# A change to a kernel

A Trainium2 kernel in raw Bass. Each change is traced through the code before it is run; then its result is given, and at the end why.

## The inputs

From the reference program:

~~~python
kernel_name = 'mk_gnn_resnorm_d2_gnn_r8_1b3ecb'
~~~

The reference program's inputs, by name, type and shape:

~~~text
x: float32 [6250, 256]
src: int32 [200000]
dst: int32 [200000]
edge_weight: float32 [200000]
node_vec: float32 [6250]
L0_gnn_gat_w: float32 [256, 256]
L0_gnn_gat_a_src: float32 [4, 64]
L0_gnn_gat_a_tgt: float32 [4, 64]
L0_gnn_gat_b: float32 [256]
L0_gnn_ln_local_g: float32 [256]
L0_gnn_ln_local_b: float32 [256]
L0_gnn_ln_global_g: float32 [256]
L0_gnn_ln_global_b: float32 [256]
L0_gnn_ln2_g: float32 [256]
L0_gnn_ln2_b: float32 [256]
L0_gnn_in_proj_w: float32 [512, 256]
L0_gnn_conv_w: float32 [256, 4]
L0_gnn_conv_b: float32 [256]
L0_gnn_x_proj_w: float32 [48, 256]
L0_gnn_dt_proj_w: float32 [256, 16]
L0_gnn_dt_proj_b: float32 [256]
L0_gnn_A_log: float32 [256, 16]
L0_gnn_D_param: float32 [256]
L0_gnn_out_proj_w: float32 [256, 256]
L0_gnn_wl: float32 [256, 256]
L0_gnn_wg: float32 [256, 256]
L0_gnn_ff1_w: float32 [512, 256]
L0_gnn_ff1_b: float32 [512]
L0_gnn_ff2_w: float32 [256, 512]
L0_gnn_ff2_b: float32 [256]
L1_gnn_W: float32 [256, 256]
L1_gnn_b: float32 [256]
L1_gnn_gamma: float32 [256]
L1_gnn_beta: float32 [256]
~~~

## The kernel

This version passes the check below. Parts that the changes do not touch are left out, as marked.

~~~python
from contextlib import ExitStack
import concourse.bass as bass
from concourse import mybir
F32 = mybir.dt.float32
BF16 = mybir.dt.bfloat16
I32 = mybir.dt.int32
ALU = mybir.AluOpType
ACT = mybir.ActivationFunctionType
AX = mybir.AxisListType
N, E, D = 6250, 200000, 256
HEADS, HD = 4, 64
TP = 125
TILES = N // TP
KB = 8
EP = 128
EDGES_SB = KB * EP
NSB = 4 * -(-E // (4 * EDGES_SB))
NOWHERE = 1 << 20
W = 48
NA = N + W + 6
LANE = 64
BOTH = LANE + W
ROW = D + HEADS
DSTATE, DCONV, DTR = 16, 4, 16
CH = 250
CT = CH // TP
NCH = N // CH
# ... lines 28 to 34 left out
        self.eng, self.sem, self.n = eng, sem, 0
# ... lines 36 to 47 left out
class Parts:
    def __init__(self, nc, stack, prefix):
        self.nc, self.stack, self.prefix, self.sems = nc, stack, prefix, []
    def sb(self, name, shape, dt=F32):
        return self.stack.enter_context(self.nc.sbuf_tensor(self.prefix + name, shape, dt))
    def ps(self, name, shape, dt=F32):
        return self.stack.enter_context(self.nc.psum_tensor(self.prefix + name, shape, dt))
    def sem(self, name):
        self.sems.append(self.nc.alloc_semaphore(self.prefix + name))
        return self.sems[-1]
    def close(self):
        self.nc.clear_and_free_semaphores(self.sems)
# ... lines 60 to 69 left out
def tables_block(nc, A, S, K):
    G = 5
    GN = G * TP
    with ExitStack() as stack:
        M = Parts(nc, stack, "tab_")
# ... lines 75 to 98 left out
        link_v, pad_ready, pad_out = M.sem("link_v"), M.sem("pad_ready"), M.sem("pad_out")
        PAIRS = TILES // G // 2
        with nc.Block() as block:
# ... lines 102 to 161 left out
            def _(act):
                act.wait_ge(vw_done, 1)
                act.wait_ge(weights_in, 48)
                act.copy(waug[:, :, D:], psw[:, :, :]).then_inc(vw_copied, 1)
                def step(i, first):
                    for par in range(2):
# ... lines 168 to 170 left out
                        for j in range(G):
                            act.wait_ge(proj_done, i * (2 * G) + par * G + j + 1)
                            act.copy(rows[:, par, j], psr[j][:, :]).then_inc(proj_copied, 1)
# ... lines 174 to 177 left out
            def _(v):
# ... lines 179 to 183 left out
                v.tensor_tensor(span[:, :], lowhigh[:, 1], lowhigh[:, 0], ALU.subtract).then_inc(span_ready, 1)
# ... lines 185 to 205 left out
def local_block(nc, A, S, K):
    SLOTS = 3
    HALF = KB // 2
# ... lines 209 to 212 left out
    RT = 5
# ... lines 214 to 219 left out
    def order():
        def whole(s):
            for part in ("score", "weigh", "sum"):
                yield part, s, 0
        yield "prepare", 0, 0
        s = 0
        for b in range(HBLOCKS):
            h = b * HPER
            yield "score", s, 0
            yield "count", h, 0
            yield "count", h + 1, 0
            yield "weigh", s, 0
            yield "count", h + 2, 0
            yield "count", h + 3, 0
            yield "sum", s, 0
            yield "count", h + 4, 0
            s += 1
        yield "degrees", 0, 0
# ... lines 238 to 245 stand in the diff
            yield "weigh", s, 0
# ... lines 247 to 256 stand in the diff
        assert len(rest) <= len(units)
        at = 0
        for j, (i, n) in enumerate(units):
            yield "unit", i, n
            while at < (j + 1) * len(rest) // len(units):
                yield rest[at]
                at += 1
    with ExitStack() as stack:
        M = Parts(nc, stack, "loc_")
        base = M.sb("base", [128, NSB])
# ... lines 267 to 269 left out
        pen = M.sb("pen", [EP, NSB, KB], BF16)
        rows = M.sb("rows", [EP, SLOTS, KB, ROW + 1])
        sel = M.sb("sel", [EP, 4, KB, W])
        dstrow = M.sb("dstrow", [BOTH, 2, HALF * EP], I32)
# ... lines 274 to 279 stand in the diff
        leaky = M.sb("leaky", [EP, 4, KB, HEADS])
        expo = M.sb("expo", [EP, KB, HEADS])
        masked = M.sb("masked", [EP, 4, KB, HEADS])
        emax = M.sb("emax", [EP, 4, KB, HEADS])
        emax1 = M.sb("emax1", [EP, 1])
        emaxall = M.sb("emaxall", [TP, EP])
        with ExitStack() as early:
            H = Parts(nc, early, "loc_")
# ... lines 288 to 303 left out
        with ExitStack() as early:
            H = Parts(nc, early, "loc_")
# ... lines 306 to 314 left out
            before = H.sb("before", [TP, TILES])
            smaller = H.sb("smaller", [TP, TILES, 2])
            xrows = H.sb("xrows", [TP, 2, RT, D])
# ... lines 318 to 326 left out
        a_neg = M.sb("a_neg", [128, 2, DSTATE])
        state = M.sb("state", [128, 2, DSTATE])
# ... lines 329 to 348 left out
        decay = M.sb("decay", [128, 2, 2, CH])
# ... lines 350 to 363 left out
        proj = psP[:, 0:2 * CH].rearrange("p (k n) -> p k n", k=2)
        sumY = psY[:, 0:2 * CH].rearrange("p (k n) -> p k n", k=2)
        drive = [bank[:, 0:2 * CH].rearrange("p (k n) -> p k n", k=2) for bank in psB]
        sems = lambda *names: (M.sem(n) for n in names)
        rows_in = [M.sem(f"rows_in{i}") for i in range(SLOTS)]
        dstrow_in = [M.sem(f"dstrow_in{i}") for i in range(2)]
        tscore_in = [M.sem(f"tscore_in{i}") for i in range(4)]
        smax_in, split_ready, split_out = sems("smax_in", "split_ready", "split_out")
        sel_ready, x_done, scored, w_ready, weighed, summed, copied, added = sems(
            "sel_ready", "x_done", "scored", "w_ready", "weighed", "summed", "copied", "added")
        srcs_in, oh_ready, oh_used, counted, counts_turned, hist_ready, hist_out = sems(
# ... lines 375 to 381 stand in the diff
        z_done, z_left, z_copied, zs_ready, conv_done, conv_left, tanh_ready, xc_ready = sems(
            "z_done", "z_left", "z_copied", "zs_ready", "conv_done", "conv_left", "tanh_ready", "xc_ready")
        dbc_done, part1_ready, rest1_ready, part2_ready, rest2_ready, parts_ready = sems(
            "dbc_done", "part1_ready", "rest1_ready", "part2_ready", "rest2_ready", "parts_ready")
        dt_done, dt_left, mag_ready, poly_ready, dt_ready, dtx_ready = sems(
            "dt_done", "dt_left", "mag_ready", "poly_ready", "dt_ready", "dtx_ready")
# ... lines 388 to 395 stand in the diff
        link_s, emax_ready, emax_out, emax_in = sems("link_s", "emax_ready", "emax_out", "emax_in")
        def rounds(eng, body):
            turns = eng.value_load(K.rounds[0:1, 0:1], min_val=1, max_val=-(-N // W))
            with eng.Fori(0, turns):
# ... lines 400 to 404 left out
        def stages(i):
            return (lambda lag: 0 <= i - lag < NCH), i - PROJECT, i - GATES, i - SCAN, i - LEAVE
        with nc.Block() as block:
            @block.sync
            def _(sp):
# ... lines 410 to 414 left out
                def dst_rows(s):
                    if s >= 2:
                        sp.wait_ge(sel_ready, s - 1)
                    for a in range(2):
                        first = s * EDGES_SB + a * HALF * EP
                        sp.dma_start(dstrow[a * LANE:a * LANE + W, s % 2], A.dst_sel[first:first + HALF * EP].partition_broadcast(W)
                                     ).then_inc(dstrow_in[s % 2], 16)
                def target_rows(s):
                    if s >= 4:
                        sp.wait_ge(x_done, s - 3)
                    at = sp.value_load(base_i[0:1, s:s + 1], min_val=0, max_val=N)
                    for a in range(2):
                        sp.dma_start(tscore[a * LANE:a * LANE + W, s % 4, a],
                                     S.stgt[bass.ds(at, W), :].rearrange("n (c g) -> n c g", c=SPLITS)).then_inc(tscore_in[s % 4], 16)
                def x_tiles(q):
                    sp.dma_start(xrows[:, q % 2], A.x[q * RT * TP:(q + 1) * RT * TP].rearrange("(t p) c -> p t c", p=TP)
                                 ).then_inc(xrows_in[q % 2], 16)
                def prepare():
# ... lines 433 to 451 left out
                    sp.wait_ge(hist_out, 16)
                    sp.dma_start(degrow[:, :], S.deg[0:N].rearrange("(t p) -> t p", p=TP)).then_inc(key_parts_in, 16)
                def key_rows():
                    sp.wait_ge(key_ready, 1)
# ... lines 456 to 464 stand in the diff
                        sp.dma_start(t[:, :, :], a.rearrange("(k p) n -> p k n", p=128)).then_inc(params_in, 16)
                    x_cols = A.x_wT.rearrange("(k p) n -> p k n", p=128)
                    sp.dma_start(x_w[:, :, 0:DTR], x_cols[:, :, 0:DTR]).then_inc(params_in, 16)
                    for at in (32, 64, 96):
                        sp.dma_start(x_w[:, :, at:at + BC], x_cols[:, :, DTR:DTR + BC]).then_inc(params_in, 16)
                    sp.dma_start(dt_w[:, :], A.dt_wT).then_inc(params_in, 16)
                    for t, a in ((conv_w, A.conv_w), (conv_b, A.conv_b), (dt_b, A.dt_b), (d_par, A.d_param), (a_log, A.a_log)):
                        sp.dma_start(t[:, :, :], a).then_inc(params_in, 16)
                def unit(i, n):
                    on, a, b, c, e = stages(i)
                    if n == 2 and on(PROJECT) and a + 1 < NCH:
# ... lines 476 to 480 left out
                def body():
                    for what, j, n in order():
                        if what == "prepare":
                            prepare()
                        elif what == "score" and j + 3 < NSB:
                            dst_rows(j + 3)
                            target_rows(j + 3)
                        elif what == "degrees":
# ... lines 489 to 499 stand in the diff
                    sp.wait_ge(arrived, 3)
                    sp.sem_inc(go["pool"], 1)
                    sp.wait_ge(pool_left, 1)
                    for sem in (*round_sems, arrived, pool_left):
# ... lines 504 to 512 left out
            def _(pool):
                pool.wait_ge(setup_in, 32)
                def gather(s):
                    if s >= SLOTS:
                        pool.wait_ge(summed, s - SLOTS + 1)
                    for k in range(KB):
                        pool.indirect_dma_start(rows[:, s % SLOTS, k, 0:ROW], None, S.proj,
                                                bass.IndirectOffsetOnAxis(ap=src[:, s * KB + k:s * KB + k + 1], axis=0)
                                                ).then_inc(rows_in[s % SLOTS], 16)
                def scatter(q):
                    pool.wait_ge(rank_ready, q + 1)
# ... lines 524 to 530 stand in the diff
                    if on(GATES) and n == 1:
                        pool.wait_ge(tanh_ready, b + 1)
                        if b >= 2:
                            pool.wait_ge(y_ready, b - 1)
                        pool.tensor_tensor(xc[:, slot], tanh[:, :, :], conv[:, :, :], ALU.mult).then_inc(xc_ready, 1)
                    if on(GATES) and n == 13:
                        pool.wait_ge(poly_ready, b + 1)
                        if b >= 2:
                            pool.wait_ge(decay_ready, (b - 1) * DSTATE)
                            pool.wait_ge(bx_ready, (b - 1) * DSTATE)
                        pool.tensor_tensor(dt[:, slot], series[:, :, :], pos[:, :, :], ALU.add).then_inc(dt_ready, 1)
                        pool.wait_ge(dt_ready, b + 1)
                        pool.tensor_tensor(dtx[:, slot], dt[:, slot], xc[:, slot], ALU.mult).then_inc(dtx_ready, 1)
                    if on(GATES) and n == 15:
# ... lines 545 to 547 left out
                        pool.tensor_tensor(zs[:, slot], tz[:, :, :], z[:, :, :], ALU.mult).then_inc(zs_ready, 1)
                def body():
                    for what, j, n in order():
                        if what == "prepare":
                            gather(0)
                            gather(1)
                        elif what == "score" and j + 2 < NSB:
                            gather(j + 2)
                        elif what == "rank" and j % RT == RT - 1:
                            scatter(j // RT)
                        elif what == "unit":
                            unit(j, n)
                    pool.wait_ge(zs_ready, NCH)
# ... lines 561 to 567 stand in the diff
                    pool.sem_inc(pool_left, 1)
                    pool.wait_ge(go["pool"], 2)
                    pool.sem_clear(go["pool"])
                rounds(pool, body)
            @block.tensor
            def _(pe):
                def exchange(s):
# ... lines 575 to 578 left out
                    if 0 <= s - JOINED:
                        b = s - JOINED
                        pe.wait_ge(copied, b + 1)
                        for half in range(2):
                            last = nc.tensor.matmul(psT[:, half * W:(half + 1) * W], part[:, b % 2, half * 128:(half + 1) * 128],
                                                    stack_id[:, :], start=True, stop=True)
                        last = nc.tensor.matmul(psT[0:HEADS + 1, 2 * W:3 * W], part[:, b % 2, D:], stack_id[:, :], start=True, stop=True)
                    if s + 1 < NSB:
                        b = s + 1
                        pe.wait_ge(sel_ready, b + 1)
# ... lines 589 to 593 left out
                    last.then_inc(x_done, 1)
# ... lines 595 to 611 left out
                def key_columns():
                    pe.wait_ge(key_ready, 1)
                    pe.wait_ge(hist_ready, 1)
                    nc.tensor.transpose(psP[0:TP, 0:TILES], keyrow[:, :], K.ident[0:TILES, 0:TILES]).then_inc(col_done, 1)
                def rank(t):
                    pe.wait_ge(strip_ready, t + 1)
                    if t % RT == RT - 1:
                        pe.wait_ge(rank_ready, t // RT + 1)
# ... lines 620 to 622 left out
                    last.then_inc(strip_summed, 1)
                def spread_b(c, n, slot):
                    if c * DSTATE + n >= 2:
                        pe.wait_ge(scanned, c * DSTATE + n - 1)
                    nc.tensor.matmul(drive[n % 2], pick[:, n:n + 1].to_broadcast([128, 128]),
                                     parts[:, slot].unsqueeze(1).to_broadcast([128, 2, CH]), start=True, stop=True).then_inc(b_done, 1)
                def spread_c(c, n, slot):
                    if c * DSTATE + n >= 1:
                        pe.wait_ge(hc_ready, c * DSTATE + n)
                    nc.tensor.matmul(psC[:, 0:CH], pick[:, DSTATE + n:DSTATE + n + 1].to_broadcast([128, 128]),
                                     parts[:, slot], start=True, stop=True).then_inc(c_done, 1)
                def sum_state(c, n):
                    pe.wait_ge(hc_ready, c * DSTATE + n + 1)
                    if n == 0 and c >= 1:
                        pe.wait_ge(y_left, c)
                    nc.tensor.matmul(sumY, K.ident[:, :], hc[:, n % 2], start=(n == 0), stop=(n == DSTATE - 1)).then_inc(y_summed, 1)
                def unit(i, n):
# ... lines 640 to 691 left out
                    if n == 10 and on(LEAVE):
                        if on(GATES):
                            pe.wait_ge(dt_left, b + 1)
                        else:
                            pe.wait_ge(z_left, NCH)
# ... lines 697 to 716 left out
                def body():
                    for what, j, n in order():
# ... lines 719 to 726 left out
                        elif what == "degrees":
                            degrees()
                        elif what == "keys":
                            key_columns()
                        elif what == "rank" and j < TILES - 1:
                            rank(j)
                        elif what == "unit":
                            unit(j, n)
                    pe.wait_ge(x_done, NSB + 3)
                    pe.wait_ge(out_done, NCH)
# ... lines 737 to 739 left out
            def _(act):
                def weights(s):
                    act.wait_ge(scored, s + 1)
                    if s >= 1:
# ... lines 744 to 749 stand in the diff
                        act.wait_ge(x_done, s + 2)
                    act.copy(part[:, s % 2], psA[:, 0:ROW + 1]).then_inc(copied, 1)
                def degrees():
                    act.wait_ge(oh_used, HSTEPS)
                    act.copy(counts[:, :], psh).then_inc(counted, 1)
                    act.wait_ge(counts_turned, 1)
                    act.copy(hist[:, :], psP[0:HI, 0:LO]).then_inc(hist_ready, 1)
                def key_columns():
                    act.wait_ge(col_done, 1)
# ... lines 759 to 778 stand in the diff
                        if on(PROJECT) and n == 3:
                            if a >= 1:
                                act.wait_ge(conv_done, a)
                                link(act.copy(xin[:, :, 0:DCONV - 1], xin[:, :, CH:]))
                            act.wait_ge(main_done, a + 1)
                            act.copy(xin[:, :, DCONV - 1:], proj).then_inc(main_copied, 1)
                        if on(PROJECT) and n == 5:
# ... lines 786 to 788 left out
                            for half in range(2):
                                act.activation(tanh[:, half], proj[:, half], ACT.Tanh, bias=conv_b[:, half])
                            for half in range(2):
                                last = act.activation(conv[:, half], proj[:, half], ACT.Identity, bias=conv_b[:, half])
                            last.then_inc(conv_left, 1)
                            act.wait_ge(conv_left, a + 1)
                            act.activation(tanh[:, :, :], tanh[:, :, :], ACT.Copy, bias=1.0).then_inc(tanh_ready, 1)
                        if on(GATES) and n == 7:
                            act.wait_ge(dbc_done, b + 1)
                            act.copy(dt_rows[:, :], proj[0:DTR, 0])
                            act.copy(parts[:, 1 - u], proj[:, 0]).then_inc(part1_ready, 1)
                        if on(GATES) and n == 8:
                            act.wait_ge(rest1_ready, b + 1)
                            act.copy(parts[64:128, 1 - u], rest[64:128, :]).then_inc(part2_ready, 1)
                        if on(GATES) and n == 9:
# ... lines 804 to 809 left out
                            for half in range(2):
                                act.activation(pos[:, half], proj[:, half], ACT.Relu, bias=dt_b[:, half])
                            act.activation(mag[:, :, :], mag[:, :, :], ACT.Exp, scale=-1.0).then_inc(dt_left, 1)
                            act.wait_ge(dt_left, b + 1)
                            act.activation(series[:, :, :], mag[:, :, :], ACT.Copy, scale=LOG1P[0]).then_inc(mag_ready, 1)
                        if on(GATES) and n == 10:
                            act.wait_ge(rest2_ready, b + 1)
                            act.copy(parts[96:128, 1 - u], rest[96:128, :]).then_inc(parts_ready, 1)
                        if on(LEAVE) and n == 11:
# ... lines 819 to 821 left out
                            act.copy(yrows[:, :, :], psO).then_inc(out_copied, 1)
                        if on(GATES) and n == 14:
                            act.wait_ge(z_done, b + 1)
                            if b >= 1:
                                act.wait_ge(zs_ready, b)
                            link(act.activation(tz[:, :, :], proj, ACT.Tanh, scale=0.5))
# ... lines 828 to 835 stand in the diff
                            degrees()
                        elif what == "keys":
                            key_columns()
                        elif what == "enter":
                            act.wait_ge(params_in, 16 * 12)
                            act.activation(a_neg[:, :, :], a_log[:, :, :], ACT.Exp).then_inc(a_ready, 1)
                        elif what == "unit":
                            unit(j, n)
                    act.wait_ge(copied, NSB)
                    act.wait_ge(out_copied, NCH)
                    act.wait_ge(z_copied, NCH)
# ... lines 847 to 849 left out
            def _(v):
# ... lines 851 to 853 left out
                v.memset(dstrow[:, :, :], -1)
# ... lines 855 to 857 left out
                v.tensor_tensor(stack_id[:, :], K.ident[0:BOTH, 0:W], K.ident[0:BOTH, LANE:BOTH], ALU.add)
                v.tensor_copy(pidx2[:, :], K.pidx[0:BOTH, :])
                setup(v.tensor_copy(base[:, :], K.low[:, :]))
                v.tensor_scalar(pidx2[LANE:BOTH, :], K.pidx[LANE:BOTH, :], float(LANE), None, ALU.subtract)
                v.tensor_copy(base_i[:, :], base[0:1, :])
                v.wait_ge(setup_in, 32)
                spread = lambda t: t.rearrange("p (n k) -> p n k", k=KB)
                setup(v.tensor_tensor(spread(rel[:, :]), spread(rel[:, :].bitcast(I32)), base[:, :].unsqueeze(2).to_broadcast([EP, NSB, KB]),
                                      ALU.subtract))
                v.sem_inc(setup_done, 1)
# ... lines 868 to 873 stand in the diff
                        link(v.tensor_tensor(limit[:, :, :], K.tgt[:, :, :], K.smax[0:TP, :].unsqueeze(1).to_broadcast([TP, TILES, HEADS]), ALU.add))
                        link(v.scalar_tensor_tensor(limit[:, :, :], limit[:, :, :], 0.2, limit[:, :, :], ALU.mult, ALU.max))
                        link(v.tensor_copy(both[:, :, 1], limit[:, :, :]))
                        now = both[:, :, :, :].rearrange("p t w h -> p t (w h)")
                        for c in range(SPLITS):
                            last = v.tensor_copy(split[:, :, c], now)
                            if c < SPLITS - 1:
                                link(last)
                                link(v.tensor_tensor(left[:, :, :], now, split[:, :, c], ALU.subtract))
# ... lines 883 to 886 left out
                        v.tensor_scalar(far[:, :], rel[:, :], 0.0, NEG / 4, ALU.is_lt, ALU.mult)
                        link(v.tensor_scalar(pen[:, :, :], spread(rel[:, :]), float(W - 1), NEG / 4, ALU.is_gt, ALU.mult))
                        link(v.tensor_tensor(pen[:, :, :], pen[:, :, :], spread(far[:, :]), ALU.add))
# ... lines 890 to 893 left out
                        v.tensor_copy(lo_b[:, :], lo[:, :])
                        link(v.tensor_copy(place[:, :, :], K.iota[0:TP, 0:LO].unsqueeze(2).to_broadcast([TP, LO, HC])))
                    def select(s):
                        if s >= 4:
# ... lines 898 to 908 stand in the diff
                        v.wait_ge(x_done, s + 1)
                        v.wait_ge(rows_in[s % SLOTS], 16 * KB * (s // SLOTS + 1))
                        link(v.tensor_tensor(halves(score[:, :, :]), halves(rows[:, s % SLOTS, :, D:ROW]), psb[:, :, :, 0], ALU.add))
                        link(v.scalar_tensor_tensor(leaky[:, b], score[:, :, :], 0.2, score[:, :, :], ALU.mult, ALU.max))
                        v.tensor_tensor(halves(expo[:, :, :]), halves(leaky[:, b]), psb[:, :, :, 1], ALU.subtract).then_inc(scored, 1)
# ... lines 914 to 917 left out
                    def weigh(s):
                        v.wait_ge(w_ready, s + 1)
                        there = rows[:, s % SLOTS, :, 0:D].rearrange("p k (h f) -> p k h f", h=HEADS)
                        v.tensor_tensor(there, there, psw[:, :, :].unsqueeze(3).to_broadcast([EP, KB, HEADS, HD]), ALU.mult).then_inc(weighed, 1)
                    def add_sums(s):
                        at = v.value_load(base_i[0:1, s:s + 1], min_val=0, max_val=N)
                        v.wait_ge(x_done, s + JOINED + 2)
                        there = K.acc[:, :, bass.ds(at, W)]
# ... lines 926 to 934 left out
                    def key_rows():
# ... lines 936 to 939 left out
                        link(v.tensor_scalar(before[:, :], K.iota[0:TP, 0:TILES], float(TP), None, ALU.mult))
                    def rank(t):
# ... lines 942 to 944 left out
                        if t >= 2:
                            v.wait_ge(strip_summed, t - 1)
# ... lines 947 to 949 left out
                        v.sem_inc(strip_ready, 1)
                        link(v.scalar_tensor_tensor(seen[:, t % 2, first:first + TP], keys[:, first:first + TP], key, tri[:, :],
                                                    ALU.is_equal, ALU.mult, accum_out=smaller[:, t, 1:2]))
                        if t % RT == RT - 1:
                            group = slice(t - RT + 1, t + 1)
                            link(v.tensor_reduce(total[:, :], smaller[:, group], axis=AX.X, op=ALU.add))
# ... lines 956 to 968 stand in the diff
                        v.wait_ge(init_ready, 1)
                        for half in range(2):
                            for k in range(DCONV):
                                v.tensor_scalar(taps[:, half, k], K.ident[:, :], conv_w[:, half, k:k + 1], None, ALU.mult)
                        v.wait_ge(a_ready, 1)
                        v.tensor_scalar(a_neg[:, :, :], a_neg[:, :, :], -1.0, None, ALU.mult).then_inc(init_ready, 1)
                        v.wait_ge(init_ready, 2)
                    def push(c, n, slot):
                        v.wait_ge(b_done, c * DSTATE + n + 1)
                        v.tensor_tensor(drive[n % 2], drive[n % 2], dtx[:, slot], ALU.mult).then_inc(bx_ready, 1)
                    def unit(i, n):
                        on, a, b, c, e = stages(i)
                        u = i % 2
                        at = c * DSTATE + n + 1
                        if on(SCAN):
# ... lines 984 to 986 left out
                            v.wait_ge(bx_ready, at)
                            v.wait_ge(decay_ready, at)
                            if at >= 3:
                                v.wait_ge(hc_ready, at - 2)
# ... lines 991 to 993 left out
                            last.then_inc(scanned, 1)
                            if n + 1 < DSTATE:
                                push(c, n + 1, u)
                        if n == 0 and on(LEAVE):
                            v.wait_ge(y_summed, (e + 1) * DSTATE)
# ... lines 999 to 1005 left out
                            v.tensor_tensor(y[:, :, :], y[:, :, :], zs[:, 1 - u], ALU.mult).then_inc(y_ready, 1)
                        if n == 7 and on(GATES):
                            v.wait_ge(part1_ready, b + 1)
                            v.tensor_tensor(rest[64:128, :], proj[64:128, 0], parts[64:128, 1 - u], ALU.subtract).then_inc(rest1_ready, 1)
                        if n == 9 and on(GATES):
                            v.wait_ge(part2_ready, b + 1)
                            v.tensor_tensor(rest[96:128, :], rest[96:128, :], parts[96:128, 1 - u], ALU.subtract).then_inc(rest2_ready, 1)
# ... lines 1013 to 1021 left out
                        if on(SCAN):
                            v.wait_ge(scanned, at)
                            v.wait_ge(c_done, at)
                            if at >= 3:
                                v.wait_ge(y_summed, at - 2)
                            v.tensor_tensor(hc[:, n % 2], h[:, n % 2], psC[:, 0:CH].unsqueeze(1).to_broadcast([128, 2, CH]), ALU.mult
                                            ).then_inc(hc_ready, 1)
                    for what, j, n in order():
                        if what == "prepare":
                            prepare()
                        elif what == "score":
# ... lines 1033 to 1035 left out
                        elif what == "weigh" and j < NSB:
                            weigh(j)
                        elif what == "sum" and j >= JOINED:
                            add_sums(j - JOINED)
                        elif what == "count":
                            count(j)
                        elif what == "keys":
# ... lines 1043 to 1048 stand in the diff
                            unit(j, n)
                    link(v.tensor_scalar(base[:, :], base[:, :], float(W), float(N), ALU.add, ALU.min))
                    v.tensor_scalar(rel[:, :], rel[:, :], float(W), None, ALU.subtract)
                    link(v.tensor_copy(base_i[:, :], base[0:1, :]))
# ... lines 1053 to 1058 left out
def gcn_pass(nc, A, S, K):
    SLOTS = 5
    with ExitStack() as stack:
        M = Parts(nc, stack, "gcn_")
        base = M.sb("base", [128, NSB])
# ... lines 1064 to 1072 left out
        rows_in = [M.sem(f"rows_in{i}") for i in range(SLOTS)]
        sel_ready, summed, copied, turned, added, link_v = (M.sem(n) for n in ("sel_ready", "summed", "copied", "turned", "added", "link_v"))
        queued = rows_in
        round_sems = [sem for sem in M.sems if sem not in queued]
# ... lines 1077 to 1086 left out
        with nc.Block() as block:
# ... lines 1088 to 1101 left out
            def _(pool):
                pool.wait_ge(setup_in, 32)
                def body():
                    for s in range(NSB):
                        if s >= SLOTS:
                            pool.wait_ge(summed, s - SLOTS + 1)
                        for k in range(KB):
                            pool.indirect_dma_start(rows[:, s % SLOTS, k, :], None, S.x1d,
                                                    bass.IndirectOffsetOnAxis(ap=src[:, s * KB + k:s * KB + k + 1], axis=0)
                                                    ).then_inc(rows_in[s % SLOTS], 16)
                    pool.wait_ge(go["pool"], 1)
                    for slot in range(SLOTS):
                        pool.wait_ge(rows_in[slot], 16 * KB * len(range(slot, NSB, SLOTS)))
                    pool.dma_reset()
                    for sem in queued:
# ... lines 1117 to 1122 left out
            def _(pe):
# ... lines 1124 to 1131 left out
                def body():
                    for s in range(NSB):
                        pe.wait_ge(sel_ready, s + 1)
                        pe.wait_ge(rows_in[s % SLOTS], 16 * KB * (s // SLOTS + 1))
# ... lines 1136 to 1148 left out
            def _(act):
                def body():
                    for s in range(NSB):
# ... lines 1152 to 1154 left out
                        act.copy(part[:, s % 2], psA[s % 2][:, 0:D]).then_inc(copied, 1)
# ... lines 1156 to 1159 left out
            def _(v):
# ... lines 1161 to 1167 left out
                spread = lambda t: t.rearrange("p (n k) -> p n k", k=KB)
                setup(v.tensor_tensor(spread(rel[:, :]), spread(rel[:, :].bitcast(I32)), base[:, :].unsqueeze(2).to_broadcast([EP, NSB, KB]),
                                      ALU.subtract))
                def body():
                    link = Link(v, link_v)
                    def select(s):
                        if s >= 4:
                            v.wait_ge(summed, s - 3)
                        v.tensor_tensor(sel[:, s % 4], spread(rel[:, :])[:, s].unsqueeze(2).to_broadcast([EP, KB, W]),
                                        K.iota[0:EP, 0:W].unsqueeze(1).to_broadcast([EP, KB, W]), ALU.is_equal).then_inc(sel_ready, 1)
                    def add_sums(s):
                        at = v.value_load(base_i[0:1, s:s + 1], min_val=0, max_val=N)
# ... lines 1180 to 1197 left out
def nodes_block(nc, A, S, K):
    G = 2
# ... lines 1200 to 1204 left out
    with ExitStack() as stack:
        M = Parts(nc, stack, "node_")
# ... lines 1207 to 1214 left out
        rank = M.sb("rank", [TP, 2, G], I32)
# ... lines 1216 to 1235 left out
        var, rstd, half, square = (M.sb(n, [TP, 5, G]) for n in ("var", "rstd", "half", "square"))
# ... lines 1237 to 1242 left out
        weights_in, rank_ready = (M.sem(n) for n in ("weights_in", "rank_ready"))
# ... lines 1244 to 1253 left out
        link_v, ticks = (M.sem(n) for n in ("link_v", "ticks"))
# ... lines 1255 to 1272 left out
        with nc.Block() as block:
# ... lines 1274 to 1302 left out
            def _(pool):
                def turn(i, u, on):
                    if on(ENTER):
                        if later(i, 2):
                            hold(pool, rows_used, i - 1)
                        pool.tensor_copy(rank[:, u % 2], K.rank[:, bass.ds(i * G, G)]).then_inc(rank_ready, 1)
                        hold(pool, rank_ready, i + 1)
                        for j in range(G):
                            pool.indirect_dma_start(ym[:, u % 2, j, :], None, S.ys,
                                                    bass.IndirectOffsetOnAxis(ap=rank[:, u % 2, j:j + 1], axis=0)).then_inc(ym_in[u % 2], 16)
# ... lines 1313 to 1373 left out
            def _(act):
                halves = lambda t: t.rearrange("p (k n) -> p k n", k=2)
                act.wait_ge(weights_in, 96)
                def slices(g, first):
# ... lines 1378 to 1380 left out
                    act.copy(denT[:, :], K.acc[0:HEADS + 1, 2, bass.ds(g * GN, GN)]).then_inc(slices_ready, 1)
                slices(0, True)
                def turn(i, u, on):
                    if on(LEAVE):
                        g = i - LEAVE
                        hold(act, x1_turned, g + 1)
                        act.copy(K.acc[:, 0:2, bass.ds(g * GN, GN)], halves(psT[:, 1, 0:2 * GN])).then_inc(x1_copied, 1)
# ... lines 1388 to 1393 left out
                    if on(ENTER):
# ... lines 1395 to 1397 left out
                        act.activation(eps_e[:, :, :], bound[:, u % 2], ACT.Exp, scale=-1.0, bias=K.emax[:, 0:1]).then_inc(eps_ready, 1)
                        if not (isinstance(i, int) and i + 1 >= GROUPS):
                            slices(i + 1, False)
                    if on(MIX):
# ... lines 1402 to 1405 left out
                        act.activation(gate[:, :, :], psG[:, :, 0:D], ACT.Tanh, scale=0.5).then_inc(gate_ready, 1)
                        act.wait_ge(h_turned, g + 1)
                        act.copy(hT[:, :, :], halves(psT[:, 0, 0:2 * GN])).then_inc(h_copied, 1)
                    if on(ENTER):
                        act.wait_ge(pre_ready, i + 1)
                        act.activation(pos[:, :, :], pre[:, :, :], ACT.Relu)
                        act.activation(low[:, :, :], low[:, :, :], ACT.Exp).then_inc(elu_ready, 1)
# ... lines 1413 to 1420 left out
            def _(v):
# ... lines 1422 to 1440 left out
                def turn(i, u, on):
# ... lines 1442 to 1473 left out
                    if on(ENTER):
# ... lines 1475 to 1479 left out
                        v.tensor_tensor(pre[:, :, :].rearrange("p j (h f) -> p j h f", h=HEADS),
                                        psR[:, :, 0:D].rearrange("p j (h f) -> p j h f", h=HEADS),
                                        den[:, :, :].unsqueeze(3).to_broadcast([TP, G, HEADS, HD]), ALU.mult).then_inc(rows_used, 1)
# ... lines 1483 to 1492 left out
                    if on(MIX):
# ... lines 1494 to 1499 left out
                        v.scalar_tensor_tensor(h[:, mix], h[:, mix], 0.5, ha[:, mix], ALU.mult, ALU.add).then_inc(h_ready, 1)
# ... lines 1501 to 1529 left out
def output_block(nc, A, S, K, out):
# ... lines 1531 to 1536 left out
    with ExitStack() as stack:
        M = Parts(nc, stack, "out_")
# ... lines 1539 to 1551 left out
        var, half, square = (M.sb(n, [128, 2]) for n in ("var", "half", "square"))
# ... lines 1553 to 1558 left out
        link_v, ticks = (M.sem(n) for n in ("link_v", "ticks"))
# ... lines 1560 to 1571 left out
        with nc.Block() as block:
# ... lines 1573 to 1619 left out
            def _(act):
                def bias(c, slot):
# ... lines 1622 to 1625 left out
                def relu(q, slot):
                    for n in range(GC):
# ... lines 1628 to 1630 left out
                        for k in range(2):
                            last = act.activation(act_o[:, (slot + n) % 2, k], o[:, k, bass.ds(c * CN, CN)], ACT.Relu,
                                                  scale=gain[:, k:k + 1], bias=shift[:, k:k + 1])
# ... lines 1634 to 1639 left out
            def _(v):
# ... lines 1641 to 1647 left out
                def scale(c, slot):
                    v.wait_ge(o_done, c + 1)
                    v.tensor_tensor(o[:, :, bass.ds(c * CN, CN)], psO[:, slot, :, 0:CN],
                                    dinv[:, bass.ds(c * CN, CN)].unsqueeze(1).to_broadcast([128, 2, CN]), ALU.mult).then_inc(scaled, 1)
# ... lines 1652 to 1662 left out
                v.tensor_tensor(shift[:, :], vec[:, 2], shift[:, :], ALU.subtract).then_inc(norm_ready, 1)
# ... lines 1664 to 1693 left out
def build(nc, A, out):
    S, K = Named(), Named()
    S.proj = nc.dram_tensor("proj_rows", (N, ROW), F32).ap()
    S.stgt = nc.dram_tensor("target_scores", (NA, SPLITS * 2 * HEADS), BF16).ap()
    S.bound = nc.dram_tensor("score_bounds", (N, HEADS), F32).ap()
    S.smax = nc.dram_tensor("source_maxima", (TP * HEADS,), F32).ap()
    S.low = nc.dram_tensor("window_lows", (NSB,), F32).ap()
    S.span = nc.dram_tensor("superblock_widths", (NSB,), F32).ap()
    S.deg = nc.dram_tensor("out_degrees", (NHIST,), F32).ap()
    S.key = nc.dram_tensor("keys", (N,), F32).ap()
    S.rank = nc.dram_tensor("ranks", (N,), I32).ap()
    S.xs = nc.dram_tensor("ordered_rows", (N, D), F32).ap()
    S.ys = nc.dram_tensor("mamba_rows", (N, D), F32).ap()
    S.x1 = nc.dram_tensor("x1_rows", (N, D), F32).ap()
    S.x1d = nc.dram_tensor("x1_scaled_rows", (N, D), F32).ap()
    S.dinv = nc.dram_tensor("degree_scales", (N,), F32).ap()
    S.emax = nc.dram_tensor("score_maxima", (EP,), F32).ap()
# ... lines 1711 to 1719 left out
        K.rank = P.sb("rank", [TP, TILES], I32)
# ... lines 1721 to 1775 left out
~~~

## The check

Each version is built for the chip and then run in the instruction-level simulator with its race detector on. The run must end, and the outputs must be finite and agree with the reference within bounds. A version can fail by a data race, a semaphore race, a deadlock, NaN or inf, wrong values, a read of memory that it has not written, or a refusal by the build. The simulator fills memory that was never written with NaN and refuses most reads of bytes that still belong to an earlier tile.

## Change 1, to the kernel above

~~~diff
--- before.py
+++ after.py
@@ -238,8 +238,10 @@
         yield from whole(s)
         yield "keys", 0, 0
         yield from whole(s + 1)
+        yield "spread", 0, 0
         yield from whole(s + 2)
-        s += 3
+        yield from whole(s + 3)
+        s += 4
         for t in range(0, TILES, 2):
             yield "score", s, 0
             yield "rank", t, 0
@@ -247,10 +249,12 @@
             yield "rank", t + 1, 0
             yield "sum", s, 0
             s += 1
-        yield "enter", 0, 0
         yield from whole(s)
         yield from whole(s + 1)
-        s += 2
+        yield "retire", 0, 0
+        yield from whole(s + 2)
+        yield "enter", 0, 0
+        s += 3
         rest = [part for q in range(s, NSB) for part in whole(q)]
         rest += [("weigh", NSB, 0), ("sum", NSB, 0), ("weigh", NSB + 1, 0), ("sum", NSB + 1, 0)]
         units = [(i, n) for i in range(TURNS) for n in range(DSTATE)]
@@ -274,6 +278,7 @@
         selT = M.sb("selT", [BOTH, 2, HALF * EP], BF16)
         tscore = M.sb("tscore", [BOTH, 4, 2, SPLITS, 2 * HEADS], BF16)
         pidx2 = M.sb("pidx2", [BOTH, 1])
+        away = M.sb("away", [BOTH, NSB])
         stack_id = M.sb("stack_id", [BOTH, W])
         part = M.sb("part", [BOTH, 2, ROW + 1])
         score = M.sb("score", [EP, KB, HEADS])
@@ -375,7 +380,8 @@
             "srcs_in", "oh_ready", "oh_used", "counted", "counts_turned", "hist_ready", "hist_out")
         key_parts_in, key_ready, key_out, keys_in, col_done, col_copied = sems(
             "key_parts_in", "key_ready", "key_out", "keys_in", "col_done", "col_copied")
-        strip_ready, strip_summed, rank_ready, scattered = sems("strip_ready", "strip_summed", "rank_ready", "scattered")
+        strip_ready, strip_summed, rank_ready = sems("strip_ready", "strip_summed", "rank_ready")
+        scattered = [M.sem(f"scattered{i}") for i in range(2)]
         xrows_in = [M.sem(f"xrows_in{i}") for i in range(2)]
         params_in, pad_ready, init_ready, a_ready = sems("params_in", "pad_ready", "init_ready", "a_ready")
         x_in, x_turned, xT_ready, main_done, main_copied = sems("x_in", "x_turned", "xT_ready", "main_done", "main_copied")
@@ -388,8 +394,8 @@
         decay_ready, b_done, c_done, bx_ready, scanned, hc_ready, y_summed = sems(
             "decay_ready", "b_done", "c_done", "bx_ready", "scanned", "hc_ready", "y_summed")
         y_left, y_ready, out_done, out_copied, stored = sems("y_left", "y_ready", "out_done", "out_copied", "stored")
-        link_v, link_a, shifted = sems("link_v", "link_a", "shifted")
-        queued = [*rows_in, scattered]
+        link_v, link_a, shifted, bias_ready = sems("link_v", "link_a", "shifted", "bias_ready")
+        queued = [*rows_in, *scattered]
         round_sems = [sem for sem in M.sems if sem not in queued]
         setup_in, setup_done, arrived, pool_left = sems("setup_in", "setup_done", "arrived", "pool_left")
         go = {e: M.sem(f"go_{e}") for e in ("pe", "act", "pool", "dve")}
@@ -456,9 +462,10 @@
                     sp.dma_start(S.key.rearrange("(t p) -> t p", p=TP), keyrow[:, :]).then_inc(key_out, 16)
                     x_tiles(0)
                     x_tiles(1)
+                def spread_keys():
                     sp.wait_ge(key_out, 16)
                     sp.dma_start(keys[:, :], S.key.partition_broadcast(TP)).then_inc(keys_in, 16)
-                def enter():
+                def retire():
                     sp.wait_ge(pad_ready, 1)
                     sp.dma_start(xr[:, :, :], rows_of(S.xs, 0)).then_inc(x_in, 16)
                     for t, a in ((in_w, A.in_wT), (out_w, A.out_wT)):
@@ -489,11 +496,13 @@
                             degrees()
                         elif what == "keys":
                             key_rows()
-                        elif what == "rank" and j % RT == RT - 1 and j // RT + 2 < TILES // RT:
-                            sp.wait_ge(scattered, 16 * (j + 1))
-                            x_tiles(j // RT + 2)
-                        elif what == "enter":
-                            enter()
+                        elif what == "spread":
+                            spread_keys()
+                        elif what == "rank" and j % RT == RT - 2 and 1 <= j // RT < TILES // RT - 1:
+                            sp.wait_ge(scattered[(j // RT - 1) % 2], 16 * RT * ((j // RT + 1) // 2))
+                            x_tiles(j // RT + 1)
+                        elif what == "retire":
+                            retire()
                         elif what == "unit":
                             unit(j, n)
                     sp.wait_ge(stored, 16 * NCH)
@@ -524,7 +533,7 @@
                     pool.wait_ge(xrows_in[q % 2], 16 * (q // 2 + 1))
                     for t in range(q * RT, (q + 1) * RT):
                         pool.indirect_dma_start(S.xs, bass.IndirectOffsetOnAxis(ap=K.rank[:, t:t + 1], axis=0),
-                                                xrows[:, q % 2, t % RT, :], None).then_inc(scattered, 16)
+                                                xrows[:, q % 2, t % RT, :], None).then_inc(scattered[q % 2], 16)
                 def unit(i, n):
                     on, a, b, c, e = stages(i)
                     slot = 1 - i % 2
@@ -561,7 +570,8 @@
                     pool.wait_ge(go["pool"], 1)
                     for slot in range(SLOTS):
                         pool.wait_ge(rows_in[slot], 16 * KB * len(range(slot, NSB, SLOTS)))
-                    pool.wait_ge(scattered, 16 * TILES)
+                    for slot in range(2):
+                        pool.wait_ge(scattered[slot], 8 * TILES)
                     pool.dma_reset()
                     for sem in queued:
                         pool.sem_clear(sem)
@@ -744,6 +754,15 @@
                         act.wait_ge(weighed, s)
                     act.activation(psw[:, :, :], expo[:, :, :], ACT.Exp)
                     act.activation(rows[:, s % SLOTS, :, D:ROW], expo[:, :, :], ACT.Exp).then_inc(w_ready, 1)
+                def select_rows(s, link):
+                    if s == 0:
+                        act.wait_ge(bias_ready, 1)
+                    act.wait_ge(dstrow_in[s % 2], 32 * (s // 2 + 1))
+                    if s >= 2:
+                        act.wait_ge(x_done, s - 1)
+                    off = dstrow[:, s % 2].bitcast(F32)
+                    link(act.activation(off, dstrow[:, s % 2], ACT.Abs, bias=away[:, s:s + 1]))
+                    act.activation(selT[:, s % 2], off, ACT.Relu, scale=-1.0, bias=1.0).then_inc(sel_ready, 1)
                 def copy_sums(s):
                     act.wait_ge(summed, s + 1)
                     if s >= 2:
@@ -759,20 +778,26 @@
                     act.copy(keycol[:, :], psP[0:TP, 0:TILES]).then_inc(col_copied, 1)
                 def body():
                     link = Link(act, link_a)
+                    def decays(at):
+                        c, n = divmod(at, DSTATE)
+                        if n == 0:
+                            act.wait_ge(dt_ready, c + 1)
+                        if at >= 2:
+                            act.wait_ge(scanned, at - 1)
+                            m = (at - 2) % DSTATE
+                            act.copy(state[:, :, m:m + 1], h[:, m % 2, :, CH - 1:CH])
+                        for half in range(2):
+                            last = act.activation(decay[:, n % 2, half], dt[:, c % 2, half], ACT.Exp, scale=a_neg[:, half, n:n + 1])
+                        last.then_inc(decay_ready, 1)
                     def unit(i, n):
                         on, a, b, c, e = stages(i)
                         u = i % 2
                         if on(SCAN):
                             at = c * DSTATE + n
-                            if n == 0:
-                                act.wait_ge(dt_ready, c + 1)
-                            if at >= 2:
-                                act.wait_ge(scanned, at - 1)
-                                m = (at - 2) % DSTATE
-                                act.copy(state[:, :, m:m + 1], h[:, m % 2, :, CH - 1:CH])
-                            for half in range(2):
-                                last = act.activation(decay[:, n % 2, half], dt[:, u, half], ACT.Exp, scale=a_neg[:, half, n:n + 1])
-                            last.then_inc(decay_ready, 1)
+                            if at == 0:
+                                decays(0)
+                            if at + 1 < NCH * DSTATE:
+                                decays(at + 1)
                         if on(PROJECT) and n == 1:
                             act.wait_ge(x_turned, a + 1)
                             act.copy(xT[:, u], proj).then_inc(xT_ready, 1)
@@ -828,8 +853,13 @@
                             act.activation(z[:, :, :], proj, ACT.Copy, scale=0.5).then_inc(z_left, 1)
                             act.activation(tz[:, :, :], tz[:, :, :], ACT.Copy, bias=1.0).then_inc(z_copied, 1)
                     for what, j, n in order():
-                        if what == "score":
+                        if what == "prepare":
+                            select_rows(0, link)
+                            select_rows(1, link)
+                        elif what == "score":
                             weights(j)
+                            if j + 2 < NSB:
+                                select_rows(j + 2, link)
                         elif what == "weigh" and 1 <= j <= NSB:
                             copy_sums(j - 1)
                         elif what == "degrees":
@@ -868,6 +898,7 @@
                 def body():
                     link = Link(v, link_v)
                     def prepare():
+                        v.tensor_scalar(away[:, :], base[0:BOTH, :], -1.0, pidx2[:, 0:1], ALU.mult, ALU.subtract).then_inc(bias_ready, 1)
                         v.wait_ge(smax_in, 16)
                         link(v.tensor_reduce(K.smax[:, :], smaxall[:, :].rearrange("p (q h) -> p h q", h=HEADS), axis=AX.X, op=ALU.max))
                         v.tensor_copy(both[:, :, 0], K.tgt[:, :, :])
@@ -898,11 +929,6 @@
                             v.wait_ge(summed, s - 3)
                         v.tensor_tensor(sel[:, s % 4], spread(rel[:, :])[:, s].unsqueeze(2).to_broadcast([EP, KB, W]),
                                         K.iota[0:EP, 0:W].unsqueeze(1).to_broadcast([EP, KB, W]), ALU.is_equal)
-                        v.wait_ge(dstrow_in[s % 2], 32 * (s // 2 + 1))
-                        if s >= 2:
-                            v.wait_ge(x_done, s - 1)
-                        v.tensor_scalar(selT[:, s % 2], dstrow[:, s % 2], base[0:BOTH, s:s + 1], pidx2[:, 0:1],
-                                        ALU.subtract, ALU.is_equal).then_inc(sel_ready, 1)
                     def scores(s):
                         b = s % 4
                         halves = lambda t: t.rearrange("p (a k) h -> p a k h", a=2)
@@ -956,13 +982,15 @@
                             link(v.tensor_tensor(total[:, :], total[:, :], before[:, group], ALU.add))
                             v.wait_ge(strip_summed, t)
                             v.tensor_tensor(K.rank[:, group], total[:, :], psC[0:TP, group], ALU.subtract).then_inc(rank_ready, 1)
-                    def enter():
-                        v.wait_ge(scattered, 16 * TILES)
+                    def retire():
+                        for slot in range(2):
+                            v.wait_ge(scattered[slot], 8 * TILES)
                         v.memset(x_w[:, :, :], 0.0).then_inc(pad_ready, 1)
                         v.memset(state[:, :, :], 0.0)
                         v.memset(xin[:, :, 0:DCONV - 1], 0.0)
                         link(v.tensor_tensor(rest[:, 0:BC], K.ident[:, 32:64], K.ident[:, 64:96], ALU.add))
                         v.tensor_tensor(pick[:, :], rest[:, 0:BC], K.ident[:, 96:128], ALU.add)
+                    def enter():
                         v.wait_ge(params_in, 16 * 12)
                         v.tensor_scalar(conv_w[:, :, :], conv_w[:, :, :], 0.5, None, ALU.mult)
                         v.tensor_scalar(conv_b[:, :, :], conv_b[:, :, :], 0.5, None, ALU.mult).then_inc(init_ready, 1)
@@ -1043,6 +1071,8 @@
                             key_rows()
                         elif what == "rank":
                             rank(j)
+                        elif what == "retire":
+                            retire()
                         elif what == "enter":
                             enter()
                         elif what == "unit":
~~~

### Trace

1. The hunks in order.
   - `order()`: adds "spread" and "retire", one more `whole` before the ranks, and moves "enter" later.
   - `away` [112, 196] fp32 is new.
   - `scattered` becomes two semaphores, listed in `queued`. `bias_ready` is new.
   - SP: `key_rows` is split into `key_rows` and `spread_keys`; `enter` is renamed `retire`; the x_tiles trigger moves.
   - Pool: increments `scattered[q % 2]` and has a new end wait.
   - ACT: `select_rows` writes dstrow and selT and increments sel_ready. `decays` runs one step ahead. The body is rewired.
   - DVE: `prepare` writes `away`; `select` loses its selT half and two waits; `enter` is split.

2. Bias arithmetic. `away` = base * -1 - pidx2, with pidx2 = p on the lower lanes and p - 64 from partition 64. Abs then gives |dst - base - p|, and Relu of 1 - off gives 1 on equality and 0 for any other integer. Targets stay below 6250 and NOWHERE is 2^20, so fp32 holds them exactly. The Trainium skill (ScalarE: Activation LUTs) gives func(scale*in + bias) with one rounding, and puts relu and abs in every set. The result matches the old is_equal.

3. What about partitions 48..63, which no DMA fills? `v.memset(dstrow[:, :, :], -1)` fills them once, and Abs now overwrites them in place with float bits. First use: |-1 - base - p| is at least 49, so Relu gives 0. At s+2 those bits are read as an int32: 49.0 is about 1.11e9, which stays near 1.1e9 after the bias. Its own bits read as about 1.3e9 next time. The value remains a large positive finite number, selT stays 0, and this also holds in later rounds.

4. Ordering of the in-place pair. Abs is linked on link_a before Relu reads `off`. `dst_rows(s)` waits `sel_ready, s - 1`, which select_rows(s-2) raises from Relu, the last reader. ACT waits `dstrow_in[s % 2]` at 32*(s//2+1): 32 at s=0, 64 at s=2, 3136 at s=194, two DMAs of 16 each time. The next pair on a slot starts only after sel_ready, so no later increment can fill the count. For selT[s%2], `x_done, s - 1` covers exchange(s-3), which handled b = s-2.

5. `away` before its first read: DVE writes it first in `prepare` with `bias_ready`, and ACT waits for 1 at s=0. Its inputs base and pidx2 precede setup links. bias_ready is allocated before `round_sems`, so it is cleared per round, and rewriting `away` next round follows the round handshake. Relu's `bias=1.0` is a constant on a function other than Copy; how the builder supplies it is not printed.

6. sel now has no increment of its own. Can PE read it too early? The sum matmul needs rows that `weigh(s)` scaled in place, with `.then_inc(weighed, 1)` on DVE after select(s). The skill calls the DVE queue strict FIFO, so weighed covers sel. PE's own sum wait is in left-out lines, but it must already cover those rows. Reuse of sel keeps `summed, s - 3`. If exchange's left-out lines relied on sel_ready to order DVE's psb reads, a race would appear. The old select(s) waited x_done s-1, which fits placement right after scores(s-2), so it would not have covered scores(s-1); a separate wait is the likely reading.

7. Deadlock over select_rows. ACT at score j does weights(j), then select_rows(j+2), needing x_done j+1, already implied by scored j+1. PE exchange(j) needs select_rows(j+1), issued at score j-1. SP dst_rows(j+3) needs sel_ready j+2, from select_rows(j+1), also at score j-1. At the start, ACT needs only bias_ready and the first two loads. The last call is j=193, giving s=195 and 196 increments. No cycle.

8. scattered arithmetic. RT=5 and TILES=50. The trigger is j=8,13,...,43, q=1..8. q=1 waits scattered[0] at 80 (scatter 0) then x_tiles(2); q=2 waits scattered[1] at 80; q=3 waits scattered[0] at 160; q=8 waits scattered[1] at 320, covering scatter(7), then x_tiles(9). Every xrows slot is free by then. scatter(q+1) cannot increment before its x_tiles. Final counts are 5*80 = 400 = 8*50. Pool issues scatter(q-1) at rank 5q-1, before SP's wait at 5q+3. Both semaphores are cleared behind `arrived`, after SP and DVE have finished waiting.

9. Keys. SP issues the broadcast at "spread", after whole(s+1). Even if DVE stops inside `key_rows` for keys_in, can SP get there? Its dst_rows(s+4) needs sel_ready s+3, from select_rows(s+2) at score s, before "keys". Its target_rows(s+4) needs x_done s+1, from exchange(s-1). Both precede "keys" in every stream, so SP arrives.

10. Retire and enter. DVE retire waits both scattered counts, then memsets x_w with pad_ready; SP waits pad_ready before loading params and reading S.xs. Enter on DVE and ACT waits params_in at 192. Early-stack buffers such as xrows and keys have no user after the ranks. The assertion on `rest` loosens, as `rest` shrinks.

11. decays one ahead. At step `at`, ACT issues index at+1 and waits `scanned, at`, meaning scan at-1 from DVE step at-1. That scan needs decay_ready at, issued at step at-1. First trips: step 0 issues 0 and 1; step 1 issues 2 after scan 0; the last issue is 16*NCH-1. decay[n%2] was last read by index at-1, now finished. h[m%2] is copied before the decay increment that lets scan m+2 overwrite it. state[m] is refreshed long before scan m of the next chunk reads it.

12. Chunk edge: at n=15 ACT needs dt_ready c+2, the dt that Pool makes at n=13 of the same turn. Its source mag comes from ACT n=9, and DVE's scan 15 has its decay from step 14, so nothing waits on ACT's step 15. Is `dt[:, c % 2]` the same slot as `u`? Pool writes 1 - i%2 at GATES and the old read used i%2 one turn later. This agrees if SCAN is even; the lag constants are left out, but 0,1,2,3 fits every slot pairing shown. Pool's overwrite guard `decay_ready, (b - 1) * DSTATE` counts the same indices.

13. Space: `away` adds 784 bytes per partition; the total cannot be formed. Two more semaphores are small against the 256 on the core, of which some are reserved.

14. Weighing: no printed line gives a fault. The riskiest new access is PE's read of sel without its own increment, closed by `weighed` following it on DVE. Remaining doubt lies in the left-out exchange waits, the lag constants and the space total. The forecast is a pass.

Verdict before the run: it passes the check (chance of passing: 82 in 100).

### Result

The version passed the check. It also gave the right result on a Trainium2 chip.

## Why change 1 passed

A near version failed with a semaphore race:

~~~text
SemaphoreRace: Pool (I-5200) increments semaphore 136:loc_scattered from 80 to 96 and is not ordered after SP (I-1051)'s wait for it >= 80, which can be met by Pool (I-5133) (incremented it to 16), Pool (I-5136) (incremented it to 32), Pool (I-5139) (incremented it to 48), Pool (I-5142) (incremented it to 64), Pool (I-5145) (incremented it to 80) and also by Pool (I-5136) (incremented it to 32), Pool (I-5139) (incremented it to 48), Pool (I-5142) (incremented it to 64), Pool (I-5145) (incremented it to 80) and this update: on hardware the wait may pass after either.
~~~

From that version to this one (the hunks that bear on the fault; 3 others are left out):

~~~diff
--- before.py
+++ after.py
@@ -381,5 +381,6 @@
         key_parts_in, key_ready, key_out, keys_in, col_done, col_copied = sems(
             "key_parts_in", "key_ready", "key_out", "keys_in", "col_done", "col_copied")
-        strip_ready, strip_summed, rank_ready, scattered = sems("strip_ready", "strip_summed", "rank_ready", "scattered")
+        strip_ready, strip_summed, rank_ready = sems("strip_ready", "strip_summed", "rank_ready")
+        scattered = [M.sem(f"scattered{i}") for i in range(2)]
         xrows_in = [M.sem(f"xrows_in{i}") for i in range(2)]
         params_in, pad_ready, init_ready, a_ready = sems("params_in", "pad_ready", "init_ready", "a_ready")
@@ -499,5 +500,5 @@
                             spread_keys()
                         elif what == "rank" and j % RT == RT - 2 and 1 <= j // RT < TILES // RT - 1:
-                            sp.wait_ge(scattered, 16 * RT * (j // RT))
+                            sp.wait_ge(scattered[(j // RT - 1) % 2], 16 * RT * ((j // RT + 1) // 2))
                             x_tiles(j // RT + 1)
                         elif what == "retire":
@@ -533,5 +534,5 @@
                     for t in range(q * RT, (q + 1) * RT):
                         pool.indirect_dma_start(S.xs, bass.IndirectOffsetOnAxis(ap=K.rank[:, t:t + 1], axis=0),
-                                                xrows[:, q % 2, t % RT, :], None).then_inc(scattered, 16)
+                                                xrows[:, q % 2, t % RT, :], None).then_inc(scattered[q % 2], 16)
                 def unit(i, n):
                     on, a, b, c, e = stages(i)
~~~

The delicate place is the reuse of `xrows`. SP now waits at rank 8, just before Pool reaches `scatter(1)` at rank 9.

In the near version that wait was `16 * RT * (j // RT)` = 80 on the one `scattered`. `scatter(1)` needs only `rank_ready` 2 and the early `xrows_in[1]`, so nothing holds it behind SP's wait. The message shows this: I-5200 takes the semaphore from 80 to 96, and four updates of `scatter(0)` plus that one also make 80. SP could then overwrite slot 0 while a scatter still reads it.

With `scattered[q % 2]`, the next increment of `scattered[0]` after 80 is in `scatter(2)`. It stands behind `pool.wait_ge(xrows_in[q % 2], 16 * (q // 2 + 1))` = 32, which only `x_tiles(2)`, issued after SP's wait, can complete. The message gives the rule, and the Trainium skill's DMA page states it as one semaphore per in-flight slot.

The kernel before the change had one semaphore too, but waited at rank 4. Between that wait and rank 9 SP issued `dst_rows` loads, and DVE's old `select` waited on `dstrow_in`. That chain likely ordered `scatter(1)`; the call of `select` is left out.

The trace in hindsight. The forecast was right. Step 8 decided it: "scatter(q+1) cannot increment before its x_tiles", with thresholds 80, 80, 160 and 320 and a final 400, all of which recount. It did not say that this needs the split semaphore. Step 11 is false in "decay_ready at, issued at step at-1": that count comes from index at-1, which ACT issues at step at-2; its conclusion stands. Step 6 rested on left-out `exchange` lines and a guess at where `select` is called, and step 12 on left-out lag constants. The result settles those doubts and the space total.

To carry over. When a wait on a DMA-fed semaphore is moved later, check that the next increment of that semaphore depends on something issued after the wait, or is ordered after the increments that the wait counts. One semaphore per buffer slot gives this if the refill issued after the wait gates the slot's next use.
